# A change to a kernel

A Trainium2 kernel in raw Bass. Each change is traced through the code before it is run; then its result is given, and at the end why.

## The inputs

From the reference program:

~~~python
kernel_name = 'mk_conv_preact_d2_conv_nchw192_cf5e6d'
~~~

The reference program's inputs, by name, type and shape:

~~~text
x: float32 [16, 192, 56, 56]
L0_conv_Wk: float32 [192, 192]
L0_conv_Wv: float32 [192, 192]
L0_conv_Wr: float32 [192, 192]
L0_conv_Wo: float32 [192, 192]
L0_conv_ln_g: float32 [192]
L0_conv_ln_b: float32 [192]
L0_conv_w_decay: float32 [192]
L0_conv_u: float32 [192]
L1_conv_g1: float32 [192]
L1_conv_b1: float32 [192]
L1_conv_g2: float32 [192]
L1_conv_b2: float32 [192]
L1_conv_W_in_x: float32 [384, 192]
L1_conv_W_in_z: float32 [384, 192]
L1_conv_conv_w_f: float32 [384, 4]
L1_conv_conv_b_f: float32 [384]
L1_conv_W_xproj_f: float32 [44, 384]
L1_conv_W_dt_f: float32 [384, 12]
L1_conv_dt_bias_f: float32 [384]
L1_conv_A_log_f: float32 [384, 16]
L1_conv_D_f: float32 [384]
L1_conv_conv_w_b: float32 [384, 4]
L1_conv_conv_b_b: float32 [384]
L1_conv_W_xproj_b: float32 [44, 384]
L1_conv_W_dt_b: float32 [384, 12]
L1_conv_dt_bias_b: float32 [384]
L1_conv_A_log_b: float32 [384, 16]
L1_conv_D_b: float32 [384]
L1_conv_W_out: float32 [192, 384]
L1_conv_b_out: float32 [192]
~~~

## The kernel

This version passes the check below. Parts that the changes do not touch are left out, as marked.

~~~python
from contextlib import ExitStack
import concourse.bass as bass
from concourse import mybir
F32 = mybir.dt.float32
BF16 = mybir.dt.bfloat16
ALU = mybir.AluOpType
ACT = mybir.ActivationFunctionType
B, C, L = 16, 192, 3136
CP, CJ = 96, 2
T, NC = 448, 7
EJ = 3
NS = 16
R = 12
CLAMP = 30.0
NI = 2 * NC
PER = NS * EJ
N = NI * PER
CHUNK = [(0, c) for c in range(NC)] + [(1, c) for c in reversed(range(NC))]
AHEAD_B, AHEAD_M, AHEAD_E = 3, 1, 4
LAG_C, LAG_Y = 1, 4
CG = 3
NDA, NH, NPR = 6, 6, 8
YBANK, DBANK, BBANK, WBANK = (0, 1, 2), (3, 4), (5, 6), 7
class Waits:
    def __init__(self, e):
        self.e, self.at = e, {}
    def wait_ge(self, sem, value):
        if value > self.at.get(sem.num, 0):
            self.e.wait_ge(sem, value)
            self.at[sem.num] = value
def ch(c):
    return slice(c * T, (c + 1) * T)
def rev(ap, s):
    return ap[:, ::-1] if s else ap
def side_schedule():
    pe, act, dve, pool, sp = [], [], [], [], []
    for i in range(NI):
        s = CHUNK[i][0]
        t = PER * (i - 1) + 1 if i else -60
        if not s:
            dve += [(t, "ns", i, 0), (t + 2.5, "nc", i, 0)]
            pe += [(t + 1, "n1", i, 0), (t + 4.5, "n2", i, 0)]
            act += [(t + 3.5, "nq", i, 0), (t + 6, "nr", i, 0)]
            (pool if i else dve).append((t + 7, "nm", i, 0))
            x, cv, xp, tt, d = t + 8, t + 15.5, t + 26, t + 29.5, 2.5
        else:
            x, cv, xp, tt, d = t, t + 9, t + 20, t + 25, 3
        for e in range(EJ):
            pe += [(x + d * e, "x", i, e), (cv + d * e, "cv", i, e), (tt + d * e, "t", i, e)]
            act += [(x + d * e + 1.5, "xe", i, e), (cv + d * e + 1.5, "c1", i, e), (cv + d * e + 3, "c2", i, e),
                    (tt + d * e + 1.5, "t1", i, e), (tt + d * e + 3, "t2", i, e)]
            dve += [(cv + d * e + 4.5, "xc", i, e), (tt + d * e + 4.5, "td", i, e)]
            (pool if i else dve).append((tt + d * e + 5.5, "du", i, e))
        pe += [(xp, "xp", i, 0)]
        act += [(xp + 1.5, "p1", i, 0), (xp + 3.5, "p2", i, 0)]
        dve += [(xp + 2.5, "v1", i, 0), (xp + 4.5, "v2", i, 0)]
        sp += [(xp + 2, "cw", i, 0)]
    for i in range(NC, NI):
        t = PER * (i + 1) + 5
        z, d, o = t + 1.5, 3, t + 17
        if i == NI - 1:
            z, d, o = PER * i + 26, 5, t + 2
            pool += [(PER * (i + 1) + 5 + e, "g3", i, e) for e in range(EJ - 1)]
            dve += [(PER * (i + 1) + 5, "g3", i, EJ - 1)]
        for e in range(EJ):
            pe += [(z + d * e, "z", i, e)]
            act += [(z + d * e + 1.5, "z1", i, e), (z + d * e + 2.5, "z2", i, e)]
            pool += [(z + d * e + 4, "g1", i, e)]
        for k in range(CJ):
            pe += [(o + 3 * k, "o", i, k)]
            dve += [(o + 3 * k + 2.5, "ou", i, k)]
        sp += [(o + 6, "out", i, 0)]
        if i + 2 < NI:
            sp += [(o + 5, "yl", i + 2, 0)]
    for i in range(NC):
        sp += [(PER * (i + 1) + LAG_Y + 0.5, "ys", i, 0)]
    sp += [(PER * NC + LAG_Y + 1, "yl", NC, 0), (PER * NC + LAG_Y + 1, "yl", NC + 1, 0)]
    wrote = {i: t for t, name, i, _ in sp if name == "cw"}
    for G in range(NI * NS // 4):
        sp += [(max(12 * (G - CG) + 13, wrote[4 * G // NS] + 0.5), "cl", G, 0)]
    dve += [(N - 10 + 2 * k, "st", NC - 1 - k, 0) for k in range(NC - 2)]
    dve += [(N + 9.1, "st", 1, 0)]
    plans = [sorted(p, key=lambda a: a[0]) for p in (pe, act, dve, pool, sp)]
    jobs, used = {}, {}
    for k, (t, name, i, e) in enumerate(plans[0]):
        if i == 0:
            banks = [WBANK, *YBANK, *DBANK]
        elif t > N + 4:
            banks = [WBANK, *BBANK, *DBANK]
        else:
            banks = [WBANK]
        b = banks[k % len(banks)]
        jobs[name, i, e] = (k, b, used.get(b, 0))
        used[b] = used.get(b, 0) + 1
        if i == 0:
            first = dict(used)
    return plans, jobs, first
class Steps:
    def __init__(self, plan):
        self.plan, self.next = plan, 0
    def due(self, g):
        while self.next < len(self.plan) and self.plan[self.next][0] < g + 1:
            self.next += 1
            yield self.plan[self.next - 1][1:]
def program(nc, d):
    with ExitStack() as ctx:
        build(nc, d, ctx)
def build(nc, d, ctx):
    def sb(name, shape, dt=F32):
        return ctx.enter_context(nc.sbuf_tensor(name, shape, dt))
    def sem(name):
        return ctx.enter_context(nc.semaphore(name))
    ident = sb("ident", [128, 128])
# ... lines 114 to 125 left out
    wdt = [sb(f"wdt{s}", [R, 384]) for s in range(2)]
    Am = [sb(f"A{s}", [128, EJ, NS]) for s in range(2)]
    diag = [sb(f"diag{s}", [128, EJ, 4, 128]) for s in range(2)]
    vece = [sb(f"vece{s}", [128, 4, EJ]) for s in range(2)]
    tap = sb("tap", [128, 2, EJ * 4])
    mv = sb("mv", [CP, CJ, 2])
    gs = sb("gs", [CP, 6, CJ])
    st = sb("st", [CP, CJ, NC, 6])
    eps = sb("eps", [128, 1])
    x1 = sb("x1", [CP, CJ, L])
    arena_n = 35848
    arena = sb("arena", [128, arena_n])
    ps = ctx.enter_context(nc.psum_tensor("ps", [128, 8, 512], F32))
    s_ld = [sem(f"x_loaded{c}") for c in range(NC)]
    cd = nc.dram_tensor("c_rows", (2, NS, T), F32, kind="Internal").ap()
    yd = nc.dram_tensor("y_forward", (NC, 128, EJ, T), F32, kind="Internal").ap()
    def x_of(x, b):
        return x[bass.ds(b, 1)].rearrange("o (j p) n -> p (o j) n", p=CP)
    loads = [
        (ident, d["c_ident"]), (grp, d["c_grp"]), (ones, d["c_ones"]), (cen, d["c_cen"]), (sel, d["c_sel"]),
        (w0["k"], d["wk"]), (w0["v"], d["wv"]), (w0["r"], d["wr"]), (w0["o"], d["wo"]),
        (vec0[:, 0:4, :], d["vec0"]), (vec0[:, 7:8, :], d["b_out"]),
# ... lines 148 to 157 left out
    with nc.Block() as blk:
        @blk.sync
        def _(e):
            for dst, src in loads:
                e.dma_start(dst[:], src).then_inc(s_w, 16)
            for c in range(NC):
                e.dma_start(x1[:, :, ch(c)], x_of(d["x"], 0)[:, :, ch(c)]).then_inc(s_ld[c], 16)
        @blk.scalar
        def _(e):
            e.wait_ge(s_w, all_w)
            e.activation(vec0[:, 4, :], vec0[:, 2, :], ACT.Exp).then_inc(s_we, 1)
            for s in range(2):
                e.activation(Am[s][:, :, :], Am[s][:, :, :], ACT.Exp).then_inc(s_we, 1)
            e.wait_ge(s_wv, 3)
            e.activation(vec0[:, 5, :], vec0[:, 5, :], ACT.Exp).then_inc(s_we, 1)
        @blk.vector
        def _(e):
            e.wait_ge(s_w, all_w)
            e.wait_ge(s_we, 1)
            e.tensor_scalar(vec0[:, 4, :], vec0[:, 4, :], -1.0, None, ALU.mult, ALU.bypass).then_inc(s_wv, 1)
            e.wait_ge(s_wv, 1)
            e.tensor_tensor(vec0[:, 5, :], vec0[:, 4, :], vec0[:, 3, :], ALU.add).then_inc(s_wv, 1)
            e.wait_ge(s_wv, 2)
            e.tensor_scalar(vec0[:, 5, :], vec0[:, 5, :], 40.0, None, ALU.min, ALU.bypass).then_inc(s_wv, 1)
            e.wait_ge(s_we, 4)
            e.tensor_scalar(vec0[:, 5, :], vec0[:, 5, :], -1.0, None, ALU.add, ALU.bypass)
# ... lines 184 to 218 left out
    class Norm:
        def __init__(self, ph, banks):
            self.v, self.t, self.a = sem(ph + "_stat_vec"), sem(ph + "_stat_sum"), sem(ph + "_stat_exp")
            self.pm, self.pv = (ps[0:CP, b, 0:CJ] for b in banks)
        def vector(self, e, w, base):
            w.wait_ge(self.t, 1)
            e.tensor_tensor(gs[:, 0, :], mv[:, :, 0], self.pm, ALU.subtract).then_inc(self.v, 1)
            w.wait_ge(self.v, base + 1)
            e.tensor_tensor(gs[:, 1, :], gs[:, 0, :], gs[:, 0, :], ALU.mult).then_inc(self.v, 1)
            w.wait_ge(self.v, base + 2)
            e.tensor_tensor(gs[:, 2, :], mv[:, :, 1], gs[:, 1, :], ALU.add).then_inc(self.v, 1)
            w.wait_ge(self.t, 2)
            e.tensor_scalar(gs[:, 3, :], self.pv, 1e-5, None, ALU.add, ALU.bypass).then_inc(self.v, 1)
            w.wait_ge(self.a, 2)
            e.scalar_tensor_tensor(gs[:, 5, :], self.pm, -1.0, gs[:, 4, :], ALU.mult, ALU.mult).then_inc(self.v, 1)
            return base + 5
        def tensor(self, e, w, base):
            w.wait_ge(self.v, base)
            e.matmul(self.pm, grp[:, :], mv[:, :, 0], start=True, stop=True).then_inc(self.t, 1)
            w.wait_ge(self.v, base + 3)
            e.matmul(self.pv, grp[:, :], gs[:, 2, :], start=True, stop=True).then_inc(self.t, 1)
        def scalar(self, e, w, base):
            w.wait_ge(self.v, base + 4)
            e.activation(gs[:, 3, :], gs[:, 3, :], ACT.Ln).then_inc(self.a, 1)
            w.wait_ge(self.a, 1)
            e.activation(gs[:, 4, :], gs[:, 3, :], ACT.Exp, scale=-0.5).then_inc(self.a, 1)
    at = [0]
    def take(*shape, parts=128):
        n = 1
        for s in shape:
            n *= s
        o = at[0]
        at[0] += n
        assert at[0] <= arena_n, at[0]
        v = arena[0:parts, o:o + n]
        if len(shape) == 2:
            v = v.rearrange("p (a b) -> p a b", a=shape[0])
        elif len(shape) == 3:
            v = v.rearrange("p (a b c) -> p a b c", a=shape[0], b=shape[1])
        return v
# ... lines 259 to 281 left out
    UNIT = [(0, c, j) for c in range(NC) for j in range(CJ)]
    UNIT += [(1, c, j) for c in reversed(range(NC)) for j in range(CJ)]
    NU = len(UNIT)
    HALF = NU // 2
    PROJECT = [("k", kk, 0), ("v", vv, 0), ("k", kk, 1), ("v", vv, 1)]
    def ranks(U):
        return [(U - HALF - 6 - 2 * r, r) for r in range(NC) if 0 <= U - HALF - 6 - 2 * r < 6]
    ROUNDS = HALF + 6 + 2 * (NC - 1) + 6
    def kv_done(w, c, j, which):
        w.wait_ge(b_kv, 4 * c + 2 * j + which + 1)
    def added(w, c, j):
        w.wait_ge(b_yf, 2 * c + j + 1)
    def layer0_vector(e):
# ... lines 295 to 302 left out
        def normalise(c):
            for j in range(CJ):
                e.tensor_scalar(xn[:, j, ch(c)], x1[:, j, ch(c)], gs[:, 4, j:j + 1], gs[:, 5, j:j + 1],
                                ALU.mult, ALU.add).then_inc(b_xn, 1)
        normalise(0)
        normalise(1)
        for U in range(ROUNDS):
            if U % 2 == 0 and U // 2 + 2 < NC:
                normalise(U // 2 + 2)
            if U < NU:
# ... lines 313 to 327 left out
                e.tensor_tensor_scan(rev(cur, s), vec0[:, 4, j:j + 1].to_broadcast([CP, T]), rev(kk[:, j, ch(c)], s),
                                     init, ALU.add, ALU.max).then_inc(b_o, 1)
            u = U - 4
            if 0 <= u < NU:
# ... lines 332 to 340 left out
            if 0 <= u < NU:
# ... lines 342 to 352 left out
                e.tensor_tensor_scan(rev(qq[:, r, :], s), rev(a, s), rev(b, s),
                                     0.0 if first else qq[:, ro, end:end + 1], ALU.mult, ALU.add).then_inc(b_q, 1)
                w.wait_ge(b_bv, u + 1)
                e.tensor_tensor_scan(rev(pp[:, r, :], s), rev(a, s), rev(bv[:, r, :], s),
                                     0.0 if first else pp[:, ro, end:end + 1], ALU.mult, ALU.add).then_inc(b_p, 1)
                w.wait_ge(b_q, u + 1)
                e.scalar_tensor_tensor(b, b, vec0[:, 5, j:j + 1], qq[:, r, :], ALU.mult, ALU.add).then_inc(b_dn, 1)
                w.wait_ge(b_p, u + 1)
                e.scalar_tensor_tensor(bv[:, r, :], bv[:, r, :], vec0[:, 5, j:j + 1], pp[:, r, :],
                                       ALU.mult, ALU.add).then_inc(b_nu, 1)
            for k, r in ranks(U):
                c = NC - 1 - r
# ... lines 365 to 376 left out
                if k == 5:
                    for o in range(CJ):
                        x = x1[:, o, ch(c)]
                        w.wait_ge(b_ot, 2 * r + o + 1)
                        e.scalar_tensor_tensor(x, ps[0:CP, hb + o, 0:T], vec0[:, 6, o:o + 1], x,
                                               ALU.add, ALU.add).then_inc(b_xo, 1)
                        w.wait_ge(b_xo, 2 * r + o + 1)
                        e.bn_stats(st[:, o, c, :], x).then_inc(b_ag, 1)
# ... lines 385 to 387 left out
    def layer0_tensor(e):
        w = Waits(e)
        n0.tensor(e, w, 2)
        def product(out, name, j, c):
            for i in range(CJ):
                m = e.matmul(out, w0[name][:, i, j * CP:(j + 1) * CP], xn[:, i, ch(c)], start=i == 0, stop=i == 1)
            return m
        def project(c, parts):
            w.wait_ge(b_xn, 2 * c + 2)
            for p in parts:
                name, _, j = PROJECT[p]
                w.wait_ge(b_kv, 4 * (c - 1) + p + 1)
                product(ps[0:CP, p, 0:T], name, j, c).then_inc(b_pj, 1)
# ... lines 401 to 435 left out
    def layer0_scalar(e):
        e.preload_act_table_set("natural_log_exp_and_others")
        w = Waits(e)
        n0.scalar(e, w, 2)
        def project(c, parts):
            for p in parts:
                _, dst, j = PROJECT[p]
                w.wait_ge(b_pj, 4 * c + p + 1)
                e.activation(dst[:, j, ch(c)], ps[0:CP, p, 0:T], ACT.Copy).then_inc(b_kv, 1)
        project(0, range(4))
        for U in range(ROUNDS):
# ... lines 447 to 490 left out
    def layer0_pool(e):
        w = Waits(e)
        for U in range(ROUNDS):
# ... lines 494 to 517 left out
            if HALF <= u < NU:
# ... lines 519 to 521 left out
                added(w, c, j)
                e.tensor_tensor(ya, ya, tn[:, u % 2, :], ALU.add).then_inc(b_ya, 1)
    b_rc = sem("b_rchain")
    sems0 = [n0.v, n0.t, n0.a, b_xn, b_pj, b_kv, b_rt, b_rr, b_rg, b_rc, b_ed, b_o, b_d1, b_d2, b_e1, b_e2, b_bv, b_q,
# ... lines 526 to 528 left out
    nrm = take(CJ, L, parts=CP)
    yb = [take(EJ, T) for _ in range(2)]
    tmp = take(3, T)
    xh = take(EJ, T + 3)
    mid = xh[:, 0, 0:T // 2].bitcast(BF16)
    xc = [take(EJ, T) for _ in range(2)]
    dt = [take(EJ, T) for _ in range(2)]
    du = [take(EJ, T) for _ in range(2)]
    bcp = [take(T // 2).bitcast(BF16) for _ in range(2)]
    res = take(T)
    cr = take(CG * 4, T)
    da = take(NDA, T)
    hh = take(NH, T)
    pr = take(NPR, T)
    g1, g2 = tmp[:, 0, :], tmp[:, 1, :]
    car = take(NS, EJ)
    plans, jobs, first = side_schedule()
    plan_pe, plan_act, plan_dve, plan_pool, plan_sp = plans
    n1 = Norm("c", (5, 6))
    c_bc, c_mb, c_ex, c_sc, c_ca, c_mc, c_sm, c_y1, c_yb = (
        sem("c_" + k) for k in ("bcast", "mulb", "decay", "scan", "carry", "mulc", "sum", "yskip", "ychunk"))
    c_wt = sem("c_job")
    c_wf = [sem(f"c_free{b}") for b in range(8)]
    c_ns, c_nc, c_nq, c_nl, c_nr, c_nm = (sem("c_" + k) for k in ("nsc", "ncen", "nsq", "nln", "nrs", "nrm"))
    c_pad, c_cz, c_c1, c_c2, c_c3, c_xc = (sem("c_" + k) for k in ("pad", "conv", "cexp", "cln", "csig", "xc"))
    c_pb, c_pc, c_pr, c_pm, c_b2 = (sem("c_" + k) for k in ("bhi", "crow", "rank", "bmid", "blo"))
    c_t1, c_t2, c_t3, c_dt, c_du = (sem("c_" + k) for k in ("dabs", "dexp", "dln", "dt", "du"))
    c_g1, c_g2, c_g3, c_g4, c_g5, c_g6 = (sem("c_" + k) for k in ("zlin", "zexp", "zln", "zsig", "zgate", "gated"))
    s_yw = [sem(f"y_stored{k}") for k in range(2)]
    s_yr = [sem(f"y_read{k}") for k in range(2)]
    s_cw = [sem(f"c_stored{k}") for k in range(2)]
    s_cl = [sem(f"c_loaded{k}") for k in range(CG)]
    s_out = sem("x_stored")
    sems1 = [n1.v, n1.t, n1.a, c_bc, c_mb, c_ex, c_sc, c_ca, c_mc, c_sm, c_y1, c_yb, c_wt, *c_wf, c_ns, c_nc, c_nq,
             c_nl, c_nr, c_nm, c_pad, c_cz, c_c1, c_c2, c_c3, c_xc, c_pb, c_pc, c_pr, c_pm, c_b2, c_t1, c_t2, c_t3,
             c_dt, c_du, c_g1, c_g2, c_g3, c_g4, c_g5, c_g6, *s_yw, *s_yr, *s_cw, *s_cl, s_out]
    def filled(w, name, i, e=0):
        w.wait_ge(c_wt, jobs[name, i, e][0] + 1)
    def bank_of(name, i, e=0):
        return jobs[name, i, e][1]
    def freed(w, name, i, e=0):
        _, b, k = jobs[name, i, e]
        w.wait_ge(c_wf[b], k + 1)
    def halo(i):
        s, c = CHUNK[i]
        t0 = c * T
        lo, hi = (max(t0 - 3, 0), t0 + T) if not s else (t0, min(t0 + T + 3, L))
        return lo, hi, lo - (t0 - 3) if not s else 0
    def old_chunk(w, i):
        w.wait_ge(c_ex, PER * (i - 1))
        w.wait_ge(c_mb, PER * (i - 1))
        w.wait_ge(c_yb, EJ * (i - 1))
    def layer1_tensor(e):
        w = Waits(e)
        n1.tensor(e, w, 0)
        steps = Steps(plan_pe)
        def job(name, i, k):
            _, b, n = jobs[name, i, k]
            w.wait_ge(c_wf[b], n)
            return ps[:, b, 0:T]
        def side(g):
            for name, i, k in steps.due(g):
                s, c = CHUNK[i]
                if name == "n1":
                    w.wait_ge(c_ns, 2 * c + 2)
                    o = job(name, i, k)
                    for j in range(CJ):
                        m = e.matmul(o[0:CP, :], ones[:, :], nrm[:, j, ch(c)], start=j == 0, stop=j == 1)
                    m.then_inc(c_wt, 1)
                if name == "n2":
                    w.wait_ge(c_nq, 2 * c + 2)
                    o = job(name, i, k)
                    for j in range(CJ):
                        m = e.matmul(o[0:CP, :], ones[:, :], tmp[0:CP, j, :], start=j == 0, stop=j == 1)
                    m.then_inc(c_wt, 1)
                if name == "x":
                    lo, hi, _ = halo(i)
                    w.wait_ge(c_nm, 2 * min(i + 1, NC))
                    job(name, i, k)
                    for j in range(CJ):
                        m = e.matmul(ps[:, bank_of(name, i, k), 0:hi - lo], wx[:, j, k * 128:(k + 1) * 128],
                                     nrm[:, j, lo:hi], start=j == 0, stop=j == 1)
                    m.then_inc(c_wt, 1)
                if name == "cv":
                    freed(w, "x", i, k)
                    w.wait_ge(c_pad, i // NC + 1)
                    o = job(name, i, k)
                    for q in range(4):
                        h = 3 - q if s else q
                        m = e.matmul(o, diag[s][:, k, q, :], xh[:, k, h:h + T], start=q == 0, stop=q == 3)
                    m.then_inc(c_wt, 1)
                if name == "xp":
                    o = job(name, i, k)
                    for j in range(EJ):
                        w.wait_ge(c_xc, EJ * i + j + 1)
                        m = e.matmul(o, xpw[s][:, j, :], xc[i % 2][:, j, :], start=j == 0, stop=j == EJ - 1)
                    m.then_inc(c_wt, 1)
                if name == "t":
                    w.wait_ge(c_pr, i + 1)
                    o = job(name, i, k)
                    e.matmul(o, wdt[s][:, k * 128:(k + 1) * 128], res[0:R, :], start=True, stop=True).then_inc(c_wt, 1)
                if name == "z":
                    o = job(name, i, k)
                    for j in range(CJ):
                        m = e.matmul(o, wz[:, j, k * 128:(k + 1) * 128], nrm[:, j, ch(c)], start=j == 0, stop=j == 1)
                    m.then_inc(c_wt, 1)
                if name == "o":
                    o = job(name, i, k)
                    for j in range(EJ):
                        w.wait_ge(c_g6, EJ * (i - NC) + j + 1)
                        m = e.matmul(o[0:CP, :], wout[:, j, k * CP:(k + 1) * CP], yb[i % 2][:, j, :],
                                     start=j == 0, stop=j == EJ - 1)
                    m.then_inc(c_wt, 1)
        side(-10)
        for g in range(-5, N + LAG_Y):
            v, r = divmod(g + AHEAD_B, EJ)
            if r == 0 and 0 <= v < NI * NS:
                i, n = divmod(v, NS)
                w.wait_ge(c_pm, i + 1)
                w.wait_ge(c_b2, i + 1)
                w.wait_ge(c_mb, EJ * (v - 1))
                e.matmul(ps[:, BBANK[v % 2], 0:T], sel[:, n, :], bcp[i % 2][:, :], start=True,
                         stop=True).then_inc(c_bc, 1)
            u = g - LAG_Y
            if 0 <= u < N:
                i, (n, k) = u // PER, divmod(u % PER, EJ)
                if n == 0:
                    w.wait_ge(c_yb, EJ * (i - 1) + k + 1)
                    w.wait_ge(c_wf[YBANK[k]], first.get(YBANK[k], 0))
                w.wait_ge(c_mc, u + 1)
                e.matmul(ps[:, YBANK[k], 0:T], ident[:, :], pr[:, u % NPR, :], start=n == 0,
                         stop=n == NS - 1).then_inc(c_sm, 1)
            side(g)
        w.wait_ge(c_yb, EJ * NI)
        side(N + 200)
    def layer1_vector(e):
        w = Waits(e)
        w.wait_ge(n1.v, n1.vector(e, w, 0))
        steps = Steps(plan_dve)
        def side(g):
            for name, i, k in steps.due(g):
                if name == "st":
                    w.wait_ge(s_ld[i], 16)
# ... lines 672 to 675 left out
                if name == "ns":
                    for j in range(CJ):
                        e.tensor_scalar(nrm[:, j, ch(c)], x1[:, j, ch(c)], gs[:, 4, j:j + 1], gs[:, 5, j:j + 1],
                                        ALU.mult, ALU.add).then_inc(c_ns, 1)
                if name == "nc":
                    filled(w, "n1", i)
                    b = bank_of("n1", i)
                    o = nrm[:, 0, ch(c)]
                    e.tensor_tensor(o, o, ps[0:CP, b, 0:T], ALU.subtract).then_inc(c_nc, 1)
                    o = nrm[:, 1, ch(c)]
                    e.tensor_tensor(o, o, ps[0:CP, b, 0:T], ALU.subtract).then_inc(c_wf[b], 1)
                if name == "nm":
                    w.wait_ge(c_nr, c + 1)
# ... lines 689 to 696 left out
                if name == "v1":
                    filled(w, "xp", i)
                    w.wait_ge(c_pr, i + 1)
                    b = bank_of("xp", i)
                    e.tensor_tensor(res[64:128, :], ps[64:128, b, 0:T], bcp[i % 2][64:128, :],
                                    ALU.subtract).then_inc(c_wf[b], 1)
                if name == "v2":
                    w.wait_ge(c_pm, i + 1)
                    e.tensor_tensor(bcp[i % 2][96:128, :], res[96:128, :], mid[96:128, :],
                                    ALU.subtract).then_inc(c_b2, 1)
                if name == "td":
                    w.wait_ge(c_t3, EJ * i + k + 1)
                    o = dt[i % 2][:, k, :]
                    e.tensor_tensor(o, o, du[i % 2][:, k, :], ALU.add).then_inc(c_dt, 1)
                if name == "du":
                    w.wait_ge(c_dt, EJ * i + k + 1)
                    e.tensor_tensor(du[i % 2][:, k, :], dt[i % 2][:, k, :], xc[i % 2][:, k, :],
                                    ALU.mult).then_inc(c_du, 1)
                if name == "g3":
                    w.wait_ge(c_g5, EJ * (i - NC) + k + 1)
                    w.wait_ge(c_yb, EJ * i + k + 1)
                    w.wait_ge(c_g6, EJ * (i - NC) + k)
                    y = yb[i % 2][:, k, :]
                    e.tensor_tensor(y, y, xh[:, k, 0:T], ALU.mult).then_inc(c_g6, 1)
                if name == "ou":
                    filled(w, "o", i, k)
                    b = bank_of("o", i, k)
                    x = x1[:, k, ch(c)]
                    e.scalar_tensor_tensor(x, ps[0:CP, b, 0:T], vec0[:, 7, k:k + 1], x, ALU.add,
                                           ALU.add).then_inc(c_wf[b], 1)
                if name == "ns" and i in (0, NC):
                    pass
        def pad(i):
            z = xh[:, :, 0:3] if not CHUNK[i][0] else xh[:, :, T:T + 3]
            if i:
                filled(w, "cv", i - 1, EJ - 1)
            e.memset(z, 0.0).then_inc(c_pad, 1)
        def multiply(g):
            i, (n, k) = g // PER, divmod(g % PER, EJ)
            v = i * NS + n
            w.wait_ge(c_bc, v + 1)
            w.wait_ge(c_du, EJ * i + k + 1)
            w.wait_ge(c_sc, g - 1)
            if g < 2:
                w.wait_ge(c_wf[DBANK[g]], first.get(DBANK[g], 0))
            e.tensor_tensor(ps[:, DBANK[g % 2], 0:T], du[i % 2][:, k, :], ps[:, BBANK[v % 2], 0:T],
                            ALU.mult).then_inc(c_mb, 1)
        def scan(g):
            i, (n, k) = g // PER, divmod(g % PER, EJ)
            s = CHUNK[i][0]
            w.wait_ge(c_ex, g + 1)
            w.wait_ge(c_mb, g + 1)
            w.wait_ge(c_mc, g - NH + 1)
            w.wait_ge(c_ca, (g - NH) // EJ + 1)
            if i % NC:
                w.wait_ge(c_ca, (i - 1) * NS + n + 1)
            e.tensor_tensor_scan(rev(hh[:, g % NH, :], s), rev(da[:, g % NDA, :], s),
                                 rev(ps[:, DBANK[g % 2], 0:T], s), car[:, n, k:k + 1] if i % NC else 0.0,
                                 ALU.mult, ALU.add).then_inc(c_sc, 1)
        def output(g):
            i, (n, k) = g // PER, divmod(g % PER, EJ)
            s = CHUNK[i][0]
            o = yb[i % 2][:, k, :]
            skip = vece[s][:, 2, k:k + 1]
            if s and n == NS - 2:
                w.wait_ge(s_yr[i % 2], 16 * ((i - NC) // 2 + 1))
                e.scalar_tensor_tensor(o, xc[i % 2][:, k, :], skip, o, ALU.mult, ALU.add).then_inc(c_y1, 1)
            if n == NS - 1:
                w.wait_ge(c_sm, g + 1)
                y = ps[:, YBANK[k], 0:T]
                if not s:
                    w.wait_ge(s_yw[i % 2], 16 * (i // 2))
                    e.scalar_tensor_tensor(o, xc[i % 2][:, k, :], skip, y, ALU.mult, ALU.add).then_inc(c_yb, 1)
                else:
                    w.wait_ge(c_y1, EJ * (i - NC) + k + 1)
                    e.tensor_tensor(o, o, y, ALU.add).then_inc(c_yb, 1)
        pad(0)
        side(-10)
        for g in range(-1, N + LAG_Y):
            if 0 <= g < N:
                scan(g)
            if g + AHEAD_M < N:
                multiply(g + AHEAD_M)
            if g >= LAG_Y:
                output(g - LAG_Y)
            if g == PER * (NC - 1):
                pad(NC)
            side(g)
        side(N + 200)
    def layer1_scalar(e):
        e.preload_act_table_set("natural_log_exp_and_others")
        w = Waits(e)
        n1.scalar(e, w, 0)
        steps = Steps(plan_act)
        def side(g):
            for name, i, k in steps.due(g):
                s, c = CHUNK[i]
                DT, DU = dt[i % 2], du[i % 2]
                if name == "nq":
                    freed(w, "n1", i)
                    w.wait_ge(c_nm, 2 * c)
                    for j in range(CJ):
                        e.activation(tmp[0:CP, j, :], nrm[:, j, ch(c)], ACT.Square).then_inc(c_nq, 1)
                if name == "nr":
                    filled(w, "n2", i)
                    b = bank_of("n2", i)
                    rs = tmp[0:CP, 2, :]
                    e.activation(rs, ps[0:CP, b, 0:T], ACT.Ln, bias=eps[0:CP, :]).then_inc(c_wf[b], 1)
                    freed(w, "n2", i)
                    e.activation(rs, rs, ACT.Exp, scale=-0.5).then_inc(c_nr, 1)
                if name == "xe":
# ... lines 808 to 813 left out
                    e.activation(xh[:, k, off:off + hi - lo], ps[:, b, 0:hi - lo], ACT.Identity,
                                 bias=bxz[:, 0, k:k + 1]).then_inc(c_wf[b], 1)
                if name == "c1":
                    filled(w, "cv", i, k)
                    old_chunk(w, i)
                    b = bank_of("cv", i, k)
                    e.activation(DU[:, k, :], ps[:, b, 0:T], ACT.Identity, bias=vece[s][:, 0, k:k + 1])
                    e.activation(DT[:, k, :], ps[:, b, 0:T], ACT.Relu, bias=vece[s][:, 3, k:k + 1]).then_inc(c_wf[b], 1)
                    freed(w, "cv", i, k)
                    e.activation(DT[:, k, :], DT[:, k, :], ACT.Exp, scale=-1.0, bias=CLAMP).then_inc(c_c1, 1)
# ... lines 824 to 828 left out
                if name == "p1":
                    filled(w, "xp", i)
                    b = bank_of("xp", i)
                    w.wait_ge(c_bc, NS * (i - 1))
                    e.activation(bcp[i % 2][:, :], ps[:, b, 0:T], ACT.Copy).then_inc(c_pb, 1)
                    if i:
                        w.wait_ge(s_cw[(i - 1) % 2], 16 * ((i - 1) // 2 + 1))
                        filled(w, "t", i - 1, EJ - 1)
                    e.activation(res[32:64, :], ps[32:64, b, 0:T], ACT.Copy).then_inc(c_pc, 1)
                    e.activation(res[0:R, :], ps[0:R, b, 0:T], ACT.Copy).then_inc(c_pr, 1)
                if name == "p2":
                    freed(w, "xp", i)
                    e.activation(bcp[i % 2][64:96, :], res[64:96, :], ACT.Copy)
                    filled(w, "cv", i, EJ - 1)
                    e.activation(mid[96:128, :], res[96:128, :], ACT.Copy).then_inc(c_pm, 1)
                if name == "t1":
                    filled(w, "t", i, k)
                    b = bank_of("t", i, k)
                    bias = vece[s][:, 1, k:k + 1]
                    w.wait_ge(c_xc, EJ * i + k + 1)
                    e.activation(DT[:, k, :], ps[:, b, 0:T], ACT.Abs, bias=bias).then_inc(c_t1, 1)
                    e.activation(DU[:, k, :], ps[:, b, 0:T], ACT.Relu, bias=bias).then_inc(c_wf[b], 1)
                    w.wait_ge(c_t1, EJ * i + k + 1)
                    e.activation(DT[:, k, :], DT[:, k, :], ACT.Exp, scale=-1.0).then_inc(c_t2, 1)
                if name == "t2":
                    w.wait_ge(c_t2, EJ * i + k + 1)
                    e.activation(DT[:, k, :], DT[:, k, :], ACT.Ln, bias=1.0).then_inc(c_t3, 1)
                if name == "z1":
                    n = EJ * (i - NC) + k
                    filled(w, "z", i, k)
                    b = bank_of("z", i, k)
                    if i == NI - 1:
                        w.wait_ge(c_g5, n)
                        w.wait_ge(c_g6, EJ * (i - NC))
                    else:
                        w.wait_ge(c_g6, n)
                    e.activation(g1, ps[:, b, 0:T], ACT.Identity, bias=bxz[:, 1, k:k + 1]).then_inc(c_g1, 1)
                    e.activation(g2, ps[:, b, 0:T], ACT.Relu, bias=bxz[:, 2, k:k + 1]).then_inc(c_wf[b], 1)
                    freed(w, "z", i, k)
                    e.activation(g2, g2, ACT.Exp, scale=-1.0, bias=CLAMP).then_inc(c_g2, 1)
                if name == "z2":
# ... lines 870 to 873 left out
                    e.activation(g2, g2, ACT.Exp, scale=-1.0).then_inc(c_g4, 1)
        def decay(g):
            i, (n, k) = g // PER, divmod(g % PER, EJ)
            s = CHUNK[i][0]
            w.wait_ge(c_dt, EJ * i + k + 1)
            w.wait_ge(c_sc, g - NDA + 1)
            e.activation(da[:, g % NDA, :], dt[i % 2][:, k, :], ACT.Exp,
                         scale=Am[s][:, k, n:n + 1]).then_inc(c_ex, 1)
        def carry(g):
            i, n = g // PER, g % PER // EJ
            r = (g - 2) % NH
            w.wait_ge(c_sc, g + 1)
            e.activation(car[:, n, :], hh[:, r:r + EJ, 0 if CHUNK[i][0] else T - 1], ACT.Copy).then_inc(c_ca, 1)
        side(-10)
        for g in range(-5, N + 1):
# ... lines 889 to 894 left out
    def layer1_pool(e):
# ... lines 896 to 899 left out
        def side(g):
            for name, i, k in steps.due(g):
                s, c = CHUNK[i]
                n = EJ * (i - NC) + k
                if name == "nm":
                    w.wait_ge(c_nr, c + 1)
                    freed(w, "n1", i)
                    for j in range(CJ):
                        o = nrm[:, j, ch(c)]
                        e.tensor_tensor(o, o, tmp[0:CP, 2, :], ALU.mult).then_inc(c_nm, 1)
                if name == "du":
                    w.wait_ge(c_dt, EJ * i + k + 1)
                    e.tensor_tensor(du[i % 2][:, k, :], dt[i % 2][:, k, :], xc[i % 2][:, k, :],
                                    ALU.mult).then_inc(c_du, 1)
                if name == "g1":
                    w.wait_ge(c_g4, n + 1)
                    if i < NI - 1:
                        e.tensor_tensor(g2, g1, g2, ALU.mult).then_inc(c_g5, 1)
                        w.wait_ge(c_g5, n + 1)
                        w.wait_ge(c_yb, EJ * i + k + 1)
                        y = yb[i % 2][:, k, :]
                        e.tensor_tensor(y, y, g2, ALU.mult).then_inc(c_g6, 1)
                    else:
                        filled(w, "cv", i, EJ - 1)
                        w.wait_ge(c_b2, i + 1)
                        e.tensor_tensor(xh[:, k, 0:T], g1, g2, ALU.mult).then_inc(c_g5, 1)
                if name == "g3":
                    w.wait_ge(c_g5, n + 1)
                    w.wait_ge(c_yb, EJ * i + k + 1)
                    y = yb[i % 2][:, k, :]
                    e.tensor_tensor(y, y, xh[:, k, 0:T], ALU.mult).then_inc(c_g6, 1)
        for g in range(0, N + LAG_C):
            if g >= LAG_C:
                u = g - LAG_C
                v = u // EJ
                w.wait_ge(c_sc, u + 1)
                w.wait_ge(s_cl[v // 4 % CG], 16 * (v // 4 // CG + 1))
                w.wait_ge(c_sm, u - NPR + 1)
                e.tensor_tensor(pr[:, u % NPR, :], hh[:, u % NH, :], cr[:, v % (4 * CG), :],
                                ALU.mult).then_inc(c_mc, 1)
            side(g)
        side(N + 200)
    def layer1_sync(e, xnext, xout):
        w = Waits(e)
        for name, i, _ in Steps(plan_sp).due(N + 200):
# ... lines 945 to 950 left out
            if name == "cl":
                G = i
                i, n = divmod(4 * G, NS)
                k = G % CG
                w.wait_ge(s_cw[i % 2], 16 * (i // 2 + 1))
                w.wait_ge(c_mc, (4 * (G - CG) + 4) * EJ)
                e.dma_start(cr[:, 4 * k:4 * k + 4, :],
                            cd[i % 2, n:n + 4, :].unsqueeze(0).to_broadcast([128, 4, T])).then_inc(s_cl[k], 16)
            if name == "ys":
                w.wait_ge(c_yb, EJ * i + EJ)
                e.dma_start(yd[i], yb[i % 2]).then_inc(s_yw[i % 2], 16)
            if name == "yl":
                for b in range(2):
                    w.wait_ge(s_yw[b], 16 * ((NC + 1 - b) // 2))
                if i - 2 >= NC:
                    filled(w, "o", i - 2, CJ - 1)
                e.dma_start(yb[i % 2], yd[CHUNK[i][1]]).then_inc(s_yr[i % 2], 16)
            if name == "out":
                c = CHUNK[i][1]
                freed(w, "o", i, 0)
                freed(w, "o", i, 1)
                e.dma_start(xout[:, :, ch(c)], x1[:, :, ch(c)]).then_inc(s_out, 16)
                w.wait_ge(s_out, 16 * (i - NC + 1))
# ... lines 974 to 979 left out
            def _(e):
                for q in sems1:
                    e.sem_clear(range(q.num, q.num + 1))
                layer0_pool(e)
# ... lines 984 to 988 left out
            def _(e):
                layer1_sync(e, xnext, xout)
# ... lines 991 to 996 left out
        def _(e):
            for k in s_ld:
                e.wait_ge(k, 16)
def kernel(**inputs):
# ... lines 1001 to 1006 left out
    def wt(a, p):
        t = a.T
        return np.ascontiguousarray(t.reshape(t.shape[0] // p, p, t.shape[1]).transpose(1, 0, 2))
    def cols(names, p):
        return np.ascontiguousarray(np.stack([v[n].reshape(-1, p).T for n in names], axis=1))
# ... lines 1012 to 1044 left out
    d = {k: nc.dram_tensor("in_" + k, a.shape, mybir.dt.from_np(a.dtype), kind="ExternalInput").ap()
         for k, a in arrays.items()}
    d["out"] = nc.dram_tensor("out_0", (B, C, L), F32, kind="ExternalOutput").ap()
# ... lines 1048 to 1051 left out
~~~

## The check

Each version is built for the chip and then run in the instruction-level simulator with its race detector on. The run must end, and the outputs must be finite and agree with the reference within bounds. A version can fail by a data race, a semaphore race, a deadlock, NaN or inf, wrong values, a read of memory that it has not written, or a refusal by the build. The simulator fills memory that was never written with NaN and refuses most reads of bytes that still belong to an earlier tile. The race detector takes semaphore waits and drains, with what follows from them, as order. Queue order serves between TensorE's matmuls and transposes, except in the row-tile case below; on another engine it does not order a compute instruction's write after an earlier compute instruction's read, whatever the distance. It also counts as data races, when nothing orders them, two engines on one PSUM bank and 32-partition quadrant, reads included; two matmuls from different row tiles of one tiling mode into one bank and quadrant; and two Pool instructions in which different Q7 cores both read or both write the same 16 partitions, the cores being counted from each operand's start partition. A wait on an engine's compute instruction covers its earlier compute instructions. Most reads of SBUF or PSUM bytes last written under another tensor's name are refused, padding included.

## Change 1, to the kernel above

~~~diff
--- before.py
+++ after.py
@@ -11,6 +11,7 @@
 EJ = 3
 NS = 16
 R = 12
+TB, NB = 112, 4
 CLAMP = 30.0
 NI = 2 * NC
 PER = NS * EJ
@@ -19,7 +20,7 @@
 AHEAD_B, AHEAD_M, AHEAD_E = 3, 1, 4
 LAG_C, LAG_Y = 1, 4
 CG = 3
-NDA, NH, NPR = 6, 6, 8
+NDA, NH, NPR = 6, 6, 6
 YBANK, DBANK, BBANK, WBANK = (0, 1, 2), (3, 4), (5, 6), 7
 class Waits:
     def __init__(self, e):
@@ -56,12 +57,12 @@
         dve += [(xp + 2.5, "v1", i, 0), (xp + 4.5, "v2", i, 0)]
         sp += [(xp + 2, "cw", i, 0)]
     for i in range(NC, NI):
-        t = PER * (i + 1) + 5
+        t = PER * (i + 1) + 8
         z, d, o = t + 1.5, 3, t + 17
         if i == NI - 1:
             z, d, o = PER * i + 26, 5, t + 2
-            pool += [(PER * (i + 1) + 5 + e, "g3", i, e) for e in range(EJ - 1)]
-            dve += [(PER * (i + 1) + 5, "g3", i, EJ - 1)]
+            pool += [(PER * (i + 1) + 8 + e, "g3", i, e) for e in range(EJ - 1)]
+            dve += [(PER * (i + 1) + 8, "g3", i, EJ - 1)]
         for e in range(EJ):
             pe += [(z + d * e, "z", i, e)]
             act += [(z + d * e + 1.5, "z1", i, e), (z + d * e + 2.5, "z2", i, e)]
@@ -72,9 +73,15 @@
         sp += [(o + 6, "out", i, 0)]
         if i + 2 < NI:
             sp += [(o + 5, "yl", i + 2, 0)]
+    for i in range(NI):
+        for e in range(EJ):
+            t = PER * (i + 1) - EJ + e + LAG_Y
+            act += [(t + 0.9, "ye", i, e)]
+            pe += [(t + 1.9, "yt", i, e)]
+            dve += [(t + 2.9, "yo", i, e)]
     for i in range(NC):
-        sp += [(PER * (i + 1) + LAG_Y + 0.5, "ys", i, 0)]
-    sp += [(PER * NC + LAG_Y + 1, "yl", NC, 0), (PER * NC + LAG_Y + 1, "yl", NC + 1, 0)]
+        sp += [(PER * (i + 1) + LAG_Y + 3.5, "ys", i, 0)]
+    sp += [(PER * NC + LAG_Y + 4, "yl", NC, 0), (PER * NC + LAG_Y + 4, "yl", NC + 1, 0)]
     wrote = {i: t for t, name, i, _ in sp if name == "cw"}
     for G in range(NI * NS // 4):
         sp += [(max(12 * (G - CG) + 13, wrote[4 * G // NS] + 0.5), "cl", G, 0)]
@@ -133,7 +140,7 @@
     st = sb("st", [CP, CJ, NC, 6])
     eps = sb("eps", [128, 1])
     x1 = sb("x1", [CP, CJ, L])
-    arena_n = 35848
+    arena_n = 36832
     arena = sb("arena", [128, arena_n])
     ps = ctx.enter_context(nc.psum_tensor("ps", [128, 8, 512], F32))
     s_ld = [sem(f"x_loaded{c}") for c in range(NC)]
@@ -542,11 +549,13 @@
     pr = take(NPR, T)
     g1, g2 = tmp[:, 0, :], tmp[:, 1, :]
     car = take(NS, EJ)
+    yt = take(EJ, 512, parts=TB)
     plans, jobs, first = side_schedule()
     plan_pe, plan_act, plan_dve, plan_pool, plan_sp = plans
     n1 = Norm("c", (5, 6))
-    c_bc, c_mb, c_ex, c_sc, c_ca, c_mc, c_sm, c_y1, c_yb = (
-        sem("c_" + k) for k in ("bcast", "mulb", "decay", "scan", "carry", "mulc", "sum", "yskip", "ychunk"))
+    c_bc, c_mb, c_ex, c_sc, c_ca, c_mc, c_sm, c_y1 = (
+        sem("c_" + k) for k in ("bcast", "mulb", "decay", "scan", "carry", "mulc", "sum", "yskip"))
+    c_ye = sem("c_yevac")
     c_wt = sem("c_job")
     c_wf = [sem(f"c_free{b}") for b in range(8)]
     c_ns, c_nc, c_nq, c_nl, c_nr, c_nm = (sem("c_" + k) for k in ("nsc", "ncen", "nsq", "nln", "nrs", "nrm"))
@@ -559,7 +568,7 @@
     s_cw = [sem(f"c_stored{k}") for k in range(2)]
     s_cl = [sem(f"c_loaded{k}") for k in range(CG)]
     s_out = sem("x_stored")
-    sems1 = [n1.v, n1.t, n1.a, c_bc, c_mb, c_ex, c_sc, c_ca, c_mc, c_sm, c_y1, c_yb, c_wt, *c_wf, c_ns, c_nc, c_nq,
+    sems1 = [n1.v, n1.t, n1.a, c_bc, c_mb, c_ex, c_sc, c_ca, c_mc, c_sm, c_y1, c_ye, c_wt, *c_wf, c_ns, c_nc, c_nq,
              c_nl, c_nr, c_nm, c_pad, c_cz, c_c1, c_c2, c_c3, c_xc, c_pb, c_pc, c_pr, c_pm, c_b2, c_t1, c_t2, c_t3,
              c_dt, c_du, c_g1, c_g2, c_g3, c_g4, c_g5, c_g6, *s_yw, *s_yr, *s_cw, *s_cl, s_out]
     def filled(w, name, i, e=0):
@@ -577,7 +586,9 @@
     def old_chunk(w, i):
         w.wait_ge(c_ex, PER * (i - 1))
         w.wait_ge(c_mb, PER * (i - 1))
-        w.wait_ge(c_yb, EJ * (i - 1))
+        for k in range(EJ):
+            if i > 1:
+                freed(w, "yt", i - 2, k)
     def layer1_tensor(e):
         w = Waits(e)
         n1.tensor(e, w, 0)
@@ -627,6 +638,12 @@
                     w.wait_ge(c_pr, i + 1)
                     o = job(name, i, k)
                     e.matmul(o, wdt[s][:, k * 128:(k + 1) * 128], res[0:R, :], start=True, stop=True).then_inc(c_wt, 1)
+                if name == "yt":
+                    w.wait_ge(c_ye, EJ * i + k + 1)
+                    o = job(name, i, k)
+                    for b in range(NB):
+                        m = e.transpose(o[:, b * TB:(b + 1) * TB], yt[:, k, b * 128:(b + 1) * 128], ident[0:TB, 0:TB])
+                    m.then_inc(c_wt, 1)
                 if name == "z":
                     o = job(name, i, k)
                     for j in range(CJ):
@@ -653,13 +670,16 @@
             if 0 <= u < N:
                 i, (n, k) = u // PER, divmod(u % PER, EJ)
                 if n == 0:
-                    w.wait_ge(c_yb, EJ * (i - 1) + k + 1)
+                    w.wait_ge(c_ye, EJ * (i - 1) + k + 1)
                     w.wait_ge(c_wf[YBANK[k]], first.get(YBANK[k], 0))
                 w.wait_ge(c_mc, u + 1)
-                e.matmul(ps[:, YBANK[k], 0:T], ident[:, :], pr[:, u % NPR, :], start=n == 0,
-                         stop=n == NS - 1).then_inc(c_sm, 1)
+                for b in range(NB):
+                    m = e.matmul(ps[0:TB, YBANK[k], b * 128:(b + 1) * 128], pr[:, u % NPR, b * TB:(b + 1) * TB],
+                                 ident[:, :], start=n == 0 and b == 0, stop=n == NS - 1 and b == NB - 1,
+                                 is_transpose=True, skip_group_check=True)
+                m.then_inc(c_sm, 1)
             side(g)
-        w.wait_ge(c_yb, EJ * NI)
+        w.wait_ge(c_ye, EJ * NI)
         side(N + 200)
     def layer1_vector(e):
         w = Waits(e)
@@ -712,9 +732,20 @@
                     w.wait_ge(c_dt, EJ * i + k + 1)
                     e.tensor_tensor(du[i % 2][:, k, :], dt[i % 2][:, k, :], xc[i % 2][:, k, :],
                                     ALU.mult).then_inc(c_du, 1)
+                if name == "yo":
+                    filled(w, "yt", i, k)
+                    b = bank_of("yt", i, k)
+                    o, y = yb[i % 2][:, k, :], ps[:, b, 0:T]
+                    if not s:
+                        w.wait_ge(s_yw[i % 2], 16 * (i // 2))
+                        e.scalar_tensor_tensor(o, xc[i % 2][:, k, :], vece[s][:, 2, k:k + 1], y, ALU.mult,
+                                               ALU.add).then_inc(c_wf[b], 1)
+                    else:
+                        w.wait_ge(c_y1, EJ * (i - NC) + k + 1)
+                        e.tensor_tensor(o, o, y, ALU.add).then_inc(c_wf[b], 1)
                 if name == "g3":
                     w.wait_ge(c_g5, EJ * (i - NC) + k + 1)
-                    w.wait_ge(c_yb, EJ * i + k + 1)
+                    freed(w, "yt", i, k)
                     w.wait_ge(c_g6, EJ * (i - NC) + k)
                     y = yb[i % 2][:, k, :]
                     e.tensor_tensor(y, y, xh[:, k, 0:T], ALU.mult).then_inc(c_g6, 1)
@@ -753,23 +784,14 @@
             e.tensor_tensor_scan(rev(hh[:, g % NH, :], s), rev(da[:, g % NDA, :], s),
                                  rev(ps[:, DBANK[g % 2], 0:T], s), car[:, n, k:k + 1] if i % NC else 0.0,
                                  ALU.mult, ALU.add).then_inc(c_sc, 1)
-        def output(g):
+        def skip(g):
             i, (n, k) = g // PER, divmod(g % PER, EJ)
             s = CHUNK[i][0]
             o = yb[i % 2][:, k, :]
-            skip = vece[s][:, 2, k:k + 1]
             if s and n == NS - 2:
                 w.wait_ge(s_yr[i % 2], 16 * ((i - NC) // 2 + 1))
-                e.scalar_tensor_tensor(o, xc[i % 2][:, k, :], skip, o, ALU.mult, ALU.add).then_inc(c_y1, 1)
-            if n == NS - 1:
-                w.wait_ge(c_sm, g + 1)
-                y = ps[:, YBANK[k], 0:T]
-                if not s:
-                    w.wait_ge(s_yw[i % 2], 16 * (i // 2))
-                    e.scalar_tensor_tensor(o, xc[i % 2][:, k, :], skip, y, ALU.mult, ALU.add).then_inc(c_yb, 1)
-                else:
-                    w.wait_ge(c_y1, EJ * (i - NC) + k + 1)
-                    e.tensor_tensor(o, o, y, ALU.add).then_inc(c_yb, 1)
+                e.scalar_tensor_tensor(o, xc[i % 2][:, k, :], vece[s][:, 2, k:k + 1], o, ALU.mult,
+                                       ALU.add).then_inc(c_y1, 1)
         pad(0)
         side(-10)
         for g in range(-1, N + LAG_Y):
@@ -778,7 +800,7 @@
             if g + AHEAD_M < N:
                 multiply(g + AHEAD_M)
             if g >= LAG_Y:
-                output(g - LAG_Y)
+                skip(g - LAG_Y)
             if g == PER * (NC - 1):
                 pad(NC)
             side(g)
@@ -853,6 +875,10 @@
                 if name == "t2":
                     w.wait_ge(c_t2, EJ * i + k + 1)
                     e.activation(DT[:, k, :], DT[:, k, :], ACT.Ln, bias=1.0).then_inc(c_t3, 1)
+                if name == "ye":
+                    w.wait_ge(c_sm, PER * (i + 1) - EJ + k + 1)
+                    filled(w, "yt", i - 1, k) if i else None
+                    e.activation(yt[:, k, :], ps[0:TB, YBANK[k], :], ACT.Copy).then_inc(c_ye, 1)
                 if name == "z1":
                     n = EJ * (i - NC) + k
                     filled(w, "z", i, k)
@@ -916,7 +942,7 @@
                     if i < NI - 1:
                         e.tensor_tensor(g2, g1, g2, ALU.mult).then_inc(c_g5, 1)
                         w.wait_ge(c_g5, n + 1)
-                        w.wait_ge(c_yb, EJ * i + k + 1)
+                        freed(w, "yt", i, k)
                         y = yb[i % 2][:, k, :]
                         e.tensor_tensor(y, y, g2, ALU.mult).then_inc(c_g6, 1)
                     else:
@@ -925,7 +951,7 @@
                         e.tensor_tensor(xh[:, k, 0:T], g1, g2, ALU.mult).then_inc(c_g5, 1)
                 if name == "g3":
                     w.wait_ge(c_g5, n + 1)
-                    w.wait_ge(c_yb, EJ * i + k + 1)
+                    freed(w, "yt", i, k)
                     y = yb[i % 2][:, k, :]
                     e.tensor_tensor(y, y, xh[:, k, 0:T], ALU.mult).then_inc(c_g6, 1)
         for g in range(0, N + LAG_C):
@@ -957,7 +983,8 @@
                 e.dma_start(cr[:, 4 * k:4 * k + 4, :],
                             cd[i % 2, n:n + 4, :].unsqueeze(0).to_broadcast([128, 4, T])).then_inc(s_cl[k], 16)
             if name == "ys":
-                w.wait_ge(c_yb, EJ * i + EJ)
+                for k in range(EJ):
+                    freed(w, "yt", i, k)
                 e.dma_start(yd[i], yb[i % 2]).then_inc(s_yw[i % 2], 16)
             if name == "yl":
                 for b in range(2):
~~~

### Trace

1. Hunks in order.
- Constants: `TB, NB = 112, 4`; `NPR` goes from 8 to 6.
- `side_schedule`: the z/g3/o times move 3 later. New side jobs appear: "ye" (ACT), "yt" (PE) and "yo" (DVE), for every i and e. "ys" and the first "yl" move 3 later.
- `arena_n`: 35848 becomes 36832.
- Arena: new `yt = take(EJ, 512, parts=TB)`.
- Semaphores: `c_yb` goes and `c_ye` comes, in `sems1` too.
- `old_chunk`: waits on `freed "yt"` of i-2.
- PE: the "yt" job transposes `yt` back into a job bank. The Y accumulation becomes four `is_transpose` matmuls per u into `ps[0:112, YBANK[k], :]`. Its chunk guard is now `c_ye`.
- DVE: "yo" replaces the end of `output`; `skip` keeps the c_y1 part. g3 waits on `freed "yt"`.
- ACT: "ye" copies a Y bank into `yt`.
- Pool g1/g3 and SP "ys" wait on `freed "yt"`.

2. Arena. The layer 1 takes were nrm 6272, yb 2688, tmp 1344, xh 1353, xc/dt/du 8064, bcp 448, res 448, cr 5376, da 2688, hh 2688, pr 3584, car 48, in all 35001. Removing 2*448 and adding 1536 gives 35641, below 36832, so the assert in `take` holds. The arena grows by 3936 bytes per partition. The other tensors are partly left out (lines 114 to 125), so the SBUF total cannot be formed.

3. The transposed accumulation. `pr[:, u % NPR, b*TB:(b+1)*TB]` is [128,112] and `ident` is [128,128], so the output is [112,128] at columns b*128. Four of these fill 512 fp32, exactly one bank.
- Is the start flag right? It is set only for n == 0 and b == 0. By the Trainium skill's PSUM page, it clears the whole 2 KiB bank over the quadrants written. 112 partitions span all four quadrants, so b=1..3 find clear bits and overwrite, and later n find them set.
- That page says 1- and 2-byte transposes never accumulate. These operands are fp32, and it reports that an fp32 transpose sets the bits; whether it adds is not stated outright. This stays a small doubt.

4. The way back. "ye" writes `yt[:, k, :]`, 112 partitions by 512, before "yt" reads it, ordered by `w.wait_ge(c_ye, EJ * i + k + 1)`. Rewriting `yt` waits on `filled(w, "yt", i - 1, k)`. Shapes: in [112,128], identity [112,112], out [128,112] at b*112, covering 448 columns. Operands and order are sound here.

5. `pr` with six slots. The Pool writes slot u%6 after `w.wait_ge(c_sm, u - NPR + 1)`. `c_sm` is raised on the last of the four matmuls, which covers the earlier three, so slot reuse is closed.

6. Bank choice for the new PE jobs. `side_schedule` picks `banks = [WBANK, *YBANK, *DBANK]` whenever `i == 0`. In the kernel before the change, every PE job with i == 0 lies before g = 0: n1 at -59, n2 at -55.5, x from -52, cv from -44.5, xp at -34, t from -30.5. These are 12 jobs, k=0..11. The list has six banks, [7,0,1,2,3,4], so each bank gets two and `first` is 2 for each. That agrees with the passing code.

7. Now the "yt" jobs with i=0. Their time is 48-3+e+4+1.9 = 50.9+e. Chunk 1 contributes 12 jobs from 2 to 35.5, k=12..23. Chunk 2's n1 at 50 is k=24. So yt(0,0), yt(0,1), yt(0,2) are k=25, 26, 27; n2 of chunk 2 at 53.5 follows. Since i is 0, they take 25%6=1, 26%6=2, 27%6=3: banks 0, 1, 2, which are the Y banks themselves.

8. Does that only move the result into a bank just evacuated? For chunk 1 the order might hold, since "ye" has read bank e by then and chunk 1's guard also waits on `c_wf`. But the code after the assignment runs for these jobs as well: `if i == 0: first = dict(used)`. After k=27, `used[0]`, `used[1]` and `used[2]` are each 3 (k=1,7,25; 2,8,26; 3,9,27). Banks 3 and 4 remain at 2 (k=4,10 and 5,11). So `first` for the three Y banks is 3.

9. Who waits on it? In `layer1_tensor`, at g=4, u=0: i=0, n=0, k=0. The wait on `c_ye` has value EJ*(-1)+1 = -2, so `Waits` emits none. Next comes `w.wait_ge(c_wf[YBANK[k]], first.get(YBANK[k], 0))`, which is c_wf[0] >= 3. The highest value PE waited for there earlier is 1, from `job` for k=7, so the cache does not suppress it.

10. Who can raise c_wf[0] to 3? Each job on bank 0 gives one increment: n2 (k=1) through "nr", cv (k=7) through "c1", and k=25 through "yo". Jobs after N+4 use banks 7, 5, 6, 3, 4. So the third increment is yo(0,0), whose first line is `filled(w, "yt", i, k)`, that is c_wt >= 26. That increment comes from yt(0,0) on PE.

11. Could PE issue yt(0,0) ahead of the blocked matmul? It is emitted by `side(50)`, after g=4 in the same PE stream. It also needs c_ye >= 1, and "ye" for (0,0) needs c_sm >= 46, hence 46 accumulations beginning with u=0. The circle is: u=0 waits on yo(0,0), which waits on yt(0,0), which waits on ye(0,0), which waits on u=45 and so on u=0. No schedule breaks it.

12. Remaining places. `multiply` waits on `first` of DBANK, still 2, so it passes. `old_chunk` for i=2 would wait on yt(0,k), never reached. The shifted "ys" and "yl" follow "yo" in time. "g1" and "g3" use `freed "yt"` consistently. The left-out parts of `side` and of the ACT loop cannot supply a third c_wf[0] increment that the count of jobs does not hold.

13. Weighing. The fp32 transposed accumulation and the unseen SBUF total are only doubts. The wait for c_wf[0] >= 3 before the first Y accumulation is certain on every schedule and is met at the start of layer 1's main loop, before any new job runs. The forecast is a deadlock.

Verdict before the run: it deadlocks (chance of passing: 3 in 100).

### Result

The version deadlocked.

~~~text
DeadlockException: Deadlock detected!
simulate(): machine quiescent with 12 timeline(s) still parked — deadlock:
  Core 0: PE waits for ACT, ACT waits for PE.
  The program has branches, so an instruction said to be still to come may never run.
  Core 0: PE is stuck at I-12564 (EventSemaphore, just before kernel.py:677): c_free0 (Sem162) is 2 and must be >= 3. ACT I-4588 (Activation, kernel.py:826) adds 1 on each pass of its loop, and ACT is stuck in that loop at I-4683; 2 more instructions would add to it.
  Core 0: ACT is stuck at I-4683 (Activation, kernel.py:826): c_job (Sem161) is 13 and must be >= 14. PE I-12513 (Matmult, kernel.py:607) adds 1 on each pass of its loop, and PE is stuck in that loop at I-12564; 230 more instructions would add to it.
  Core 0: PL is stuck at I-2320 (TensorTensor, kernel.py:964): c_sum (Sem158) is 0 and must be >= 
~~~

## Trying a fix

Steps 6 to 11 hold: PE stands before line 677 with c_free0 at 2, needing 3, because `i == 0` also selects `yt(0, e)`. ACT's c_job wait, 13 against 14, follows. Let both tests select only jobs before the accumulation: `t < 0`.

~~~diff
--- before.py
+++ after.py
@@ -91,5 +91,5 @@
     jobs, used = {}, {}
     for k, (t, name, i, e) in enumerate(plans[0]):
-        if i == 0:
+        if t < 0:
             banks = [WBANK, *YBANK, *DBANK]
         elif t > N + 4:
@@ -100,5 +100,5 @@
         jobs[name, i, e] = (k, b, used.get(b, 0))
         used[b] = used.get(b, 0) + 1
-        if i == 0:
+        if t < 0:
             first = dict(used)
     return plans, jobs, first
~~~

The twelve setup jobs all have negative times, so `first` returns to 2 for banks 0 to 4, and the yt jobs of chunk 0 go to WBANK. There each waits for the preceding job's reader, and the printed times put that reader early enough. The deadlock hid everything after it: the fp32 transposed accumulation, the shared WBANK order with left-out ACT lines, and the tail. These remain risks, while the build itself has already gone through. Chance of passing: 85 in 100.

The patched version passed the check.

The pass confirms that selecting by `t < 0` removes the circular wait, and it clears the risks that the forecast listed for the simulator; the patched version was not run on a chip. The patch cures the fault and keeps the whole change. It adds to bank 7 only the three "yt" jobs of chunk 0, where every other "yt" job but the very last, `yt(13, 2)`, already goes. The two hunks were tested only together.

## Why change 1 failed

The rule comes from the code: work must not await an increment of `c_wf` from a job that depends on that work. `if i == 0:` selects by chunk, not by time. Before the change the two agreed, since all twelve PE jobs with i = 0 lay before time 0, and that kept `first` to the setup jobs.

A chip would hang too: the wait cannot be satisfied, a cause that the Trainium skill's page on hangs names.

The trace in hindsight. The forecast was right. Steps 7 to 11 decided it and hold, as do the arena total of step 2 and the wait value -2 of step 9. One detail of step 1 is false: in the last chunk the z time does not move, since `z` is still set to `PER * i + 26` there; the forecast does not rest on it.

Step 3's doubt about fp32 transposes accumulating and step 2's unformed SBUF total are settled for the simulator and the build, since the patched version keeps those lines; for accumulation on a chip the run settles nothing. Step 12 leans partly on left-out lines of `side` and the ACT loop, but the count of bank 0 jobs carries it. The trace named no second fault, and the run of the patched version showed none.

To carry over. When jobs are added to a static schedule whose setup phase is picked by an index such as `i == 0`, recompute the bank and count tables for the late jobs that share the index, and check that no wait built from those counts needs an increment from work that itself depends on that wait.
